# A change to a kernel

A Trainium2 kernel in raw Bass. Each change is traced through the code before it is run; then its result is given, and at the end why.

## The inputs

From the reference program:

~~~python
kernel_name = 'mk_vit_tower_cls_d1_tok_img512_r4_df463e'
~~~

The reference program's inputs, by name, type and shape:

~~~text
x: float32 [16, 1, 128, 128]
cls_tok: float32 [1, 1, 128]
L0_tok_W1_w: float32 [128, 256]
L0_tok_W1_b: float32 [128]
L0_tok_W1_sw: float32 [128, 256]
L0_tok_W1_sb: float32 [128]
L0_tok_W2_w: float32 [128, 256]
L0_tok_W2_b: float32 [128]
L0_tok_W2_sw: float32 [128, 256]
L0_tok_W2_sb: float32 [128]
L0_tok_W3_w: float32 [128, 128]
L0_tok_W3_b: float32 [128]
L0_tok_eps_in1: float32 [256]
L0_tok_eps_out1: float32 [128]
L0_tok_eps_in2: float32 [256]
L0_tok_eps_out2: float32 [128]
L0_attn_w_qkv: float32 [128, 384]
L0_attn_w_out: float32 [128, 128]
L0_attn_b_out: float32 [128]
L0_attn_norm_g: float32 [1, 8, 1, 1]
L0_attn_norm_b: float32 [1, 8, 1, 1]
L0_ffn_router_w: float32 [128, 8]
L0_ffn_w1: float32 [8, 128, 512]
L0_ffn_b1: float32 [8, 512]
L0_ffn_w2: float32 [8, 512, 128]
L0_ffn_b2: float32 [8, 128]
L0_ffn_gamma: float32 [8, 128]
L0_ffn_beta: float32 [8, 128]
~~~

## The kernel

This version passes the check below. Parts that the changes do not touch are left out, as marked.

~~~python
import math
from contextlib import ExitStack
import numpy as np
import concourse.bass as bass
from concourse import mybir
F32 = mybir.dt.float32
I32 = mybir.dt.int32
U32 = mybir.dt.uint32
ALU = mybir.AluOpType
ACT = mybir.ActivationFunctionType
AX = mybir.AxisListType
P = 128
IMAGES, SIDE, PATCH = 16, 128, 16
GRID = SIDE // PATCH
PATCHES = GRID * GRID
TOKENS = IMAGES * PATCHES
FEATURES = PATCH * PATCH
HALVES = FEATURES // P
TILES = TOKENS // P
CLS = TILES // 2
NT = TILES + 1
BANK = 512
CHUNKS = TOKENS // BANK
CT = TILES // CHUNKS
HEADS, HD = 8, 16
HP = HEADS // 2
KEYS = PATCHES + 1
GROUPS = 4
VW = 2 * HD + 2
SW = 28
GT = TILES // GROUPS
GI = IMAGES // GROUPS
EXPERTS, HIDDEN = 8, 512
FT = HIDDEN // P
CHUNK_AT = [0, CLS + 1]
ROUTED = [(0, CLS + 1), (CLS + 1, CLS + 1 + CT // 2), (CLS + 1 + CT // 2, NT)]
PARTS = len(ROUTED)
PART_AT, PART_T = [0, CLS + 1, CLS + 1 + CT // 2], [CT, CT // 2, CT // 2]
PATCH_TILE = [0, CT, CT + CT // 2]
PIECES = [(0, 2), (2, CLS + 1), (CLS + 1, CLS + 3), (CLS + 3, NT)]
K = 2
SEG = NT
ROW = P + 3
FIXED = 5
FREE = (K * (TOKENS + 1) + (EXPERTS - FIXED) * (P - 1)) // P
SLOTS = FIXED + FREE
LOCAL = 4
SENT = SLOTS - LOCAL
# ... lines 49 to 51 left out
NW, FIRST_ROWS, ROW_SEMS = 10, 7, 12
# ... lines 53 to 55 left out
BODY_COLS = [("w3T", P), ("b3", P), ("pos", P), ("ident", P), ("cls", P), ("wq", P), ("wk", P), ("wv", P),
             ("wout", P), ("bout", P), ("beta_rep", P), ("sel", NT), ("router", EXPERTS), ("mask", KEYS), ("inv_n", 1),
             ("par_scaled", 2), ("par", 2), ("g_tab", HP), ("b_tab", HP), ("b_col", 1)]
def columns(spec):
    at, found = 0, {}
# ... lines 61 to 65 left out
BODY_AT, BODY_W = columns(BODY_COLS)
def vit_tower(nc, patches, noise, body, b1, w1b1, w2, gb2, out):
    ctx = ExitStack()
    with ctx:
        def sb(name, shape, dtype=F32):
            return ctx.enter_context(nc.sbuf_tensor(name, shape, dtype))
        def sem(name):
            return ctx.enter_context(nc.semaphore(name))
        rows = nc.dram_tensor("rows", ((EXPERTS * SEG + 1) * P, ROW), F32, kind="Internal").ap()
# ... lines 75 to 79 left out
        body_sb = sb("body_sb", [P, BODY_W])
# ... lines 81 to 90 left out
        D = sb("D", [P, GROUPS, HP, GI, PATCHES])
        SQ = sb("SQ", [P, GROUPS, HP, GI, PATCHES])
# ... lines 93 to 105 left out
        zeros = sb("zeros", [P, P])
        h = sb("h", [P, NT, P])
        hb_cls = sb("hb_cls", [P, P])
        st = sb("st", [P, NT, 6])
        mv = sb("mv", [P, NT, 2])
# ... lines 111 to 116 stand in the diff
        qT = sb("qT", [P, IMAGES, PATCHES])
        kTm = sb("kTm", [P, IMAGES, 2, PATCHES])
        vb = sb("vb", [P, IMAGES, HP, VW])
        xnT_cls = sb("xnT_cls", [P, 1])
# ... lines 121 to 124 left out
        after = sb("after", [P, PATCHES])
# ... lines 126 to 128 left out
        pick = sb("pick", [P, SW])
# ... lines 130 to 147 left out
        x2k = sb("x2k", [P, NT, K, ROW])
        x2 = x2k[:, :, 0, 0:P]
        x2T = last_parts[:, 2 * TOKENS:3 * TOKENS]
        x2T_cls = sb("x2T_cls", [P, 1])
# ... lines 152 to 157 left out
        slot = sb("slot", [P, SLOTS])
        iota = sb("iota", [P, NT, EXPERTS])
        keep = [sb(f"keep{c}", [P, EXPERTS, b - a]) for c, (a, b) in enumerate(ROUTED)]
        beta_sel = sb("beta_sel", [P, NT, P])
        top = sb("top", [P, NT, 8])
        top_at = sb("top_at", [P, NT, 8], U32)
        dlt = sb("dlt", [P, NT])
        ex = sb("ex", [P, NT])
        den = sb("den", [P, NT])
        hot = sb("hot", [P, K, NT, EXPERTS])
        chosen = [sb(f"chosen{c}", [P, EXPERTS, b - a]) for c, (a, b) in enumerate(ROUTED)]
        upto_tile = [sb(f"upto_tile{c}", [P, EXPERTS, b - a]) for c, (a, b) in enumerate(ROUTED)]
# ... lines 170 to 183 left out
        gateT = sb("gateT", [P, P])
        moe_eps = sb("moe_eps", [P, 1])
        w2_all = sb("w2_all", [P, EXPERTS, FT, P])
        V_BANK = [4, 5, 4, 5]
        IN_BANK = [(0, 1), (5, 6)]
        Q_BANK, K_BANK, XN_BANK = [0, 0], [1, 1], [3, 3]
        WARM, KEEP_WARM, REWARM = 16, [11, 12, 2, 2, 5], 10
        TABLES = 8 + PARTS
        X2_BANK, LG_BANK, RANK_BANK, COUNT_BANK, GATE_BANK = [6, 0, 4], [7, 1, 5], [2, 3, 6], 0, 7
        SUMS_AT, MIX_AT = [0, 2, 16, 24], [4, 10, 18, 26]
        LN_TILES = [(CLS, CLS + 1), (0, CT), (CLS + 1, NT)]
        GROUP_AT = [CHUNK_AT[g // 2] + GT * (g % 2) for g in range(GROUPS)]
        LN2_TILES = [(CLS, CLS + 1)] + [(a, a + GT) for a in GROUP_AT]
        D_flat = D[:, :, :, :, :].rearrange("p g h i k -> p (g h i k)")
        packed = [(D_flat, last_parts)[b % 2][:, b // 2 * PACK:(b // 2 + 1) * PACK] for b in range(NW)]
        token_cols = SQ_flat[:, K * NT * P:(K + 1) * NT * P]
        picks = [x for x in (xT_oT[:, 0:NT * P], xn[:, :, :].rearrange("p t d -> p (t d)"), h[:, :, :].rearrange("p t d -> p (t d)"), xsT[:, :, :, :].rearrange("p i a r -> p (i a r)")[:, 0:NT * P])]
        SUM_BANK = [0, 1, 2, 3]
        back_sb = SQ_flat[:, 0:K * NT * P].rearrange("p (t k d) -> p t k d", k=K, d=P)
        xg = [sb(f"xg{b}", [P, ROW]) for b in range(SLOTS)]
# ... lines 204 to 209 left out
        z = [(kTm_flat, gT)[b // 16][:, b % 16 * P:(b % 16 + 1) * P] for b in range(SLOTS)]
# ... lines 211 to 215 left out
        ps = ctx.enter_context(nc.psum_tensor("ps", [P, 8, BANK], F32))
# ... lines 217 to 219 left out
        def bd(name, rows=P):
            a, b = BODY_AT[name]
            return body_sb[0:rows, a:b]
# ... lines 223 to 225 left out
        ident = bd("ident")
# ... lines 227 to 231 left out
        consts_set, pow_const = sem("consts_set"), sem("pow_const")
# ... lines 233 to 244 left out
        scores_ps, D_done, squared, o_ps, sums_ps, vsum_ps = (
            sem("scores_ps"), sem("D_done"), sem("squared"), sem("o_ps"), sem("sums_ps"), sem("vsum_ps"))
        head_steps, ss_done, sd_done, mixed_done, oT_ps, oT_done = (
            sem("head_steps"), sem("ss_done"), sem("sd_done"), sem("mixed_done"), sem("oT_ps"), sem("oT_done"))
        proj_ps, acc_done = sem("proj_ps"), sem("acc_done")
        ln2_stats, ln2_sd, ln2_rstd, x2_done = sem("ln2_stats"), sem("ln2_sd"), sem("ln2_rstd"), sem("x2_done")
        x2T_ps, x2T_done = sem("x2T_ps"), sem("x2T_done")
        x2T_cls_done, x2_twice = sem("x2T_cls_done"), sem("x2_twice")
        logits_ps, topped, top_index = (
            sem("logits_ps"), sem("topped"), sem("top_index"))
        dlt_done, exp_gate, den_done, gate_set = sem("dlt_done"), sem("exp_gate"), sem("den_done"), sem("gate_set")
        hot_done, chosen_done, upto_done, place_ps = sem("hot_done"), sem("chosen_done"), sem("upto_done"), sem("place_ps")
        place_done, row_at_done = sem("place_done"), sem("row_at_done")
        count_steps, slots_done = sem("count_steps"), sem("slots_done")
        gate_k_done, gates_done = sem("gate_k_done"), sem("gates_done")
        gateT_ps, gateT_done, beta_sel_done, beta_ps, base_done = (
            sem("gateT_ps"), sem("gateT_done"), sem("beta_sel_done"), sem("beta_ps"), sem("base_done"))
        zeros_set = sem("zeros_set")
        packed_up, tables_set, upto_set = sem("packed_up"), sem("tables_set"), sem("upto_set")
        dispatched, cls_dispatched = sem("dispatched"), sem("cls_dispatched")
        xg_loaded = [sem(f"xg_loaded{b}") for b in range(ROW_SEMS + LOCAL)]
# ... lines 266 to 282 left out
        def row_sem(j):
            return j if j < ROW_SEMS else j - ROW_SEMS if j < SENT else ROW_SEMS + j - SENT
        def row_loads(j):
            return 2 if ROW_SEMS <= j < SENT else 1
        def four_values(engine, table, s, top):
            return nc.values_load_multi_w_load_instructions(
                table[0:1, s // 4 * 4:min(s // 4 * 4 + 4, FREE)], engines=(engine,), min_val=0, max_val=top)[1]
        def load_rows(queue, j, tile_j):
            queue.wait_ge(cls_dispatched, 16 * K)
            queue.wait_ge(dispatched, 16 * K * TILES)
            if row_loads(j) > 1:
                queue.wait_ge(xg_loaded[row_sem(j)], 16)
            queue.dma_start(xg[j][:, :], rows.rearrange("(t p) d -> t p d", p=P)[bass.ds(tile_j, 1), :, :]
                            .rearrange("a p d -> (a p) d")).then_inc(xg_loaded[row_sem(j)], 16)
        def load_back(queue, n):
            a, b = PIECES[n]
            queue.wait_ge(z_sent, 16 * SENT)
# ... lines 300 to 303 left out
        def _(sp):
            sp.dma_start(noise_sb[:, NF0:NOISE_W], noise[:, NF0:NOISE_W]).then_inc(factors_in, 16)
            for k in range(2):
                sp.dma_start(noise_weights(noise_sb[:, 0:NF0])[:, :, k, :], noise_weights(noise[:, 0:NF0])[:, :, k, :]).then_inc(noise_in[k], 16)
                sp.dma_start(xT[:, k, :, :], patches[:, k, :, :]).then_inc(patches_in[k], 16)
            sp.dma_start(body_sb[:, :], body).then_inc(body_in, 16)
            sp.dma_start(w2_all[:, :, :, :], w2).then_inc(w2_loaded, 16)
            sp.wait_ge(w2_loaded, 16)
            sp.wait_ge(blank_set, 2)
            for e in range(EXPERTS):
                sp.dma_start(rows[0:EXPERTS * SEG * P, :].rearrange("(e p r) d -> e p (r d)", e=EXPERTS, p=P)[e],
                             blank[:, :, :].rearrange("p r d -> p (r d)")).then_inc(rows_blank, 16)
            sp.dma_start(rows[EXPERTS * SEG * P:(EXPERTS * SEG + 1) * P, :], blank[:, 0, :]).then_inc(rows_blank, 16)
            sp.wait_ge(zeros_set, 1)
            sp.dma_start(back.rearrange("(p n) d -> p n d", p=P), zeros[:, :].unsqueeze(1).to_broadcast([P, K * NT, P])).then_inc(back_blank, 16)
            sp.dma_start(pack[:, :, 0:HIDDEN + FT], w1b1).then_inc(packed_up, 16)
            sp.dma_start(pack[:, :, HIDDEN + FT:PACK],
                         gb2.rearrange("e g d -> e (g d)").unsqueeze(0).to_broadcast([P, EXPERTS, 2 * P])).then_inc(packed_up, 16)
            sp.wait_ge(packed_up, 32)
            sp.wait_ge(gT_done, 4)
            sp.wait_ge(o_ps, GROUPS - 1)
            sp.wait_ge(squared, GROUPS - 1)
            for j in range(FIXED):
                sp.dma_start(packed[j], pack[:, j, :]).then_inc(pack_loaded[j], 16)
            sp.wait_ge(rows_blank, 16 * (EXPERTS + 1))
            sp.wait_ge(tables_set, TABLES)
            sp.wait_ge(row_at_done, 1)
            sp.wait_ge(gate_set, 1)
            sp.wait_ge(x2_twice, 1)
            for k in range(K):
                row_k = sp.value_load(row_at[0:1, k, CLS:CLS + 1], min_val=0, max_val=EXPERTS * SEG * P - 1)
                sp.dma_start(rows[bass.ds(row_k, 1), :], x2k[0:1, CLS, k, :]).then_inc(cls_dispatched, 16)
            sp.wait_ge(slots_done, 2)
            experts, tiles = {}, {}
# ... lines 338 to 342 left out
            def tile_at(s):
                if s not in tiles:
                    for i, x in enumerate(four_values(mybir.EngineType.SP, tile_of, s, EXPERTS * SEG)):
                        tiles[s // 4 * 4 + i] = x
                return tiles[s]
            def load_pack(j):
                expert_j = expert_at(j - FIXED)
                if j >= NW:
                    sp.wait_ge(u_done, j - NW + 1)
                sp.dma_start(packed[j % NW], pack[:, bass.ds(expert_j, 1), :].rearrange("p a n -> p (a n)")
                             ).then_inc(pack_loaded[j % NW], 16)
# ... lines 354 to 367 stand in the diff
                sp.wait_ge(both_added, len(PIECES) // CHUNKS * (c + 1))
                store_stripe(sp, c, 0)
            sp.wait_ge(stored, 16 * 2 * CHUNKS)
            sp.wait_ge(cls_stored, 16)
# ... lines 372 to 377 stand in the diff
            nc.gpsimd.memset(blank[:, :, :], 0.0).then_inc(blank_set, 1)
            nc.gpsimd.iota(x2k[:, :, :, P].bitcast(U32), [[K, NT], [1, K]], 0, K * NT).then_inc(tables_set, 1)
            nc.gpsimd.iota(x2k[:, :, :, P + 2], [[P, NT], [0, K]], 0, 1, allow_small_or_imprecise_dtypes=True).then_inc(tables_set, 1)
            nc.gpsimd.iota(upto[:, :], [[1, P]], 0, -1, allow_small_or_imprecise_dtypes=True).then_inc(upto_set, 1)
            nc.gpsimd.memset(seg_at[:, :, :], 0.0).then_inc(upto_set, 1)
            nc.gpsimd.iota(thr[:, :, :], [[0, EXPERTS], [P, NT]], 0, 0, allow_small_or_imprecise_dtypes=True).then_inc(upto_set, 1)
            nc.gpsimd.memset(seg_tiles[:, 0:EXPERTS], float(SEG)).then_inc(upto_set, 1)
            nc.gpsimd.iota(slot[:, :], [[1, SLOTS]], 0, 0, allow_small_or_imprecise_dtypes=True).then_inc(tables_set, 1)
            nc.gpsimd.iota(iota[:, :, :], [[0, NT], [1, EXPERTS]], 0, 0, allow_small_or_imprecise_dtypes=True).then_inc(upto_set, 1)
            nc.gpsimd.memset(ones[:, :], 1.0).then_inc(tables_set, 1)
            for c in range(PARTS):
                nc.gpsimd.memset(keep[c][:, :, :], 1.0).then_inc(upto_set, 1)
            pool.wait_ge(upto_set, 5 + PARTS)
            nc.gpsimd.iota(seg_at[0:1, :, :], [[SEG * P, EXPERTS], [0, NT]], 0, 0, allow_small_or_imprecise_dtypes=True).then_inc(tables_set, 1)
            nc.gpsimd.memset(thr[:, 0:FIXED, 0:1], float(NOWHERE)).then_inc(tables_set, 1)
            nc.gpsimd.memset(seg_tiles[:, FIXED - 1:FIXED], float(SEG - 1)).then_inc(tables_set, 1)
            nc.gpsimd.tensor_scalar(upto[:, :], upto[:, :], 0.0, -1.0, ALU.is_gt, ALU.add).then_inc(tables_set, 1)
            for c in range(PARTS):
# ... lines 396 to 402 stand in the diff
                pool.wait_ge(x2_twice, c + 1)
                for k in range(K):
                    nc.gpsimd.indirect_dma_start(
                        rows, bass.IndirectOffsetOnAxis(ap=row_at[:, k, t:t + 1], axis=0), x2k[:, t, k, :], None,
                        bounds_check=EXPERTS * SEG * P - 1, oob_is_err=False).then_inc(dispatched, 16)
            pool.wait_ge(rows_blank, 16 * (EXPERTS + 1))
            pool.wait_ge(tables_set, TABLES)
# ... lines 410 to 415 stand in the diff
            dispatch(3, 0)
            dispatch(CLS + 1, 1)
            dispatch(CLS + 2, 1)
            dispatch(CLS + 3, 2)
            dispatch(CLS + 4, 2)
            pool.wait_ge(sums_ps, GROUPS)
            nc.gpsimd.iota(token_cols, [[1, NT * P]], 0, 0, allow_small_or_imprecise_dtypes=True).then_inc(token_cols_set, 1)
            pool.wait_ge(back_blank, 16)
            def with_bias(j):
# ... lines 425 to 428 left out
                nc.gpsimd.tensor_tensor(xgb[j % 3][:, :], xg[j][:, 0:P], packed[j % NW][:, HIDDEN + FT + P:PACK],
                                        ALU.add).then_inc(xgb_done, 1)
# ... lines 431 to 435 left out
            for j in range(SLOTS):
                with_bias(j)
                if 2 <= j < SENT + 2:
                    send(j - 2)
            pool.wait_ge(both_added, 2)
            nc.gpsimd.dma_start(out[:, 0:1, :].rearrange("t r d -> r t d"),
                                acc[0:1, CLS:CLS + 1, :].to_broadcast([1, IMAGES, P])).then_inc(cls_stored, 16)
        @block.scalar
        def _(act):
            act.wait_ge(zeros_set, 1)
            nc.scalar.activation(table_scrap[:, 0:1], zeros[:, 0:1], ACT.Sqrt)
# ... lines 447 to 476 left out
            nc.scalar.activation(v_cls_b[:, :], ps[:, 7, 2:3], ACT.Copy, scale=bd("b_col")).then_inc(cls_done, 1)
            nc.scalar.copy(q_cls[:, :], ps[:, 7, 1:2]).then_inc(cls_done, 1)
            act.wait_ge(cls_done, 1)
            act.wait_ge(tables_set, TABLES)
# ... lines 481 to 492 left out
            def copy_k(c):
                act.wait_ge(k_ps, c + 1)
                for a in range(2):
                    nc.scalar.activation(kTm[:, 8 * c:8 * (c + 1), a, :],
                                         ps[:, K_BANK[c], :].rearrange("p (i r) -> p i r", r=PATCHES), ACT.Copy,
                                         scale=bd("par_scaled")[:, a:a + 1]).then_inc(k_done, 1)
# ... lines 499 to 517 left out
            def copy_norm2(c):
                a = PATCH_TILE[c] * P
                act.wait_ge(x2T_ps, c + 2)
                nc.scalar.copy(x2T[:, a:a + PART_T[c] * P], ps[:, X2_BANK[c], 0:PART_T[c] * P]).then_inc(x2T_done, 1)
            def exp_gates(c):
                a, b = ROUTED[c]
                act.wait_ge(dlt_done, c + 1)
                nc.scalar.activation(ex[:, a:b], dlt[:, a:b], ACT.Exp).then_inc(exp_gate, 1)
# ... lines 526 to 568 left out
            for t in range(NT):
                last = nc.scalar.activation(beta_sel[0:E1, t, :], bd("beta_rep", E1), ACT.Copy, scale=bd("sel", E1)[:, t:t + 1])
# ... lines 571 to 604 left out
        def _(dve):
# ... lines 606 to 629 left out
            nc.vector.tensor_tensor(b_noisy[:, :], nz("sb"), fz("eo_col"), ALU.mult).then_inc(f_done, 1)
# ... lines 631 to 645 left out
            def stats(src, sem_done, n, tiles=LN_TILES):
# ... lines 647 to 650 left out
                for t in range(a, b):
                    last = nc.vector.bn_aggr(mv[:, t, :], st[:, t, :])
# ... lines 653 to 682 left out
            def mish_start(c):
# ... lines 684 to 688 left out
                nc.vector.scalar_tensor_tensor(out=n_sb[:, sl], in0=e_sb[:, sl], scalar=2.0, in1=e_sb[:, sl],
                                               op0=ALU.add, op1=ALU.mult).then_inc(mish_dve, 1)
                dve.wait_ge(mish_dve, 3 * c + 2)
                nc.vector.tensor_scalar(m_sb[:, last_half], n_sb[:, last_half], 2.0, None, ALU.add).then_inc(mish_dve, 1)
                dve.wait_ge(mish_dve, 3 * c + 3)
            def mish_end(c):
                sl = slice(c * BANK, (c + 1) * BANK)
                dve.wait_ge(gate_read, c + 1)
                nc.vector.tensor_tensor(gn_sb[:, sl], g_sb[:, sl], n_sb[:, sl], ALU.mult).then_inc(gn_done, 1)
                dve.wait_ge(gn_done, c + 1)
                nc.vector.tensor_tensor(gn_sb[:, sl], gn_sb[:, sl], r_sb[:, sl], ALU.mult).then_inc(gT_done, 1)
                dve.wait_ge(gT_done, 2 * c + 1)
                dve.wait_ge(inner_ps, c + 1)
                nc.vector.scalar_tensor_tensor(out=gT[:, sl], in0=ps[:, IN_BANK[c][1], :], scalar=b_noisy[:, 1:2],
                                               in1=gn_sb[:, sl], op0=ALU.add, op1=ALU.mult).then_inc(gT_done, 1)
            def embed(c):
                dve.wait_ge(h_ps, c + 1)
                nc.vector.tensor_tensor(h[:, CHUNK_AT[c]:CHUNK_AT[c] + CT, :],
                                        ps[:, 4 + c, :].rearrange("p (t d) -> p t d", d=P),
                                        posb[:, :].unsqueeze(1).to_broadcast([P, CT, P]), ALU.add).then_inc(h_done, 1)
                dve.wait_ge(h_done, c + 1)
                stats(h, (bn1_done, ln_stats), c + 1)
            def evict(g):
                dve.wait_ge(scores_ps, g + 1)
                dve.wait_ge(after_set, 8)
                nc.vector.tensor_tensor(
                    D[:, g, :, :, :], ps[:, 0:HP, 0:GI * PATCHES].rearrange("p h (i k) -> p h i k", k=PATCHES),
                    after[:, :].unsqueeze(1).unsqueeze(1).to_broadcast([P, HP, GI, PATCHES]), ALU.mult).then_inc(D_done, 1)
            def head_sums(g):
# ... lines 718 to 720 left out
                nc.vector.tensor_scalar(mu[:, g, :, :], sums, bd("inv_n"), None, ALU.mult).then_inc(head_steps, 1)
                dve.wait_ge(head_steps, SUMS_AT[g] + 1)
                nc.vector.tensor_tensor(m2[:, g, :, :], mu[:, g, :, :], sums, ALU.mult).then_inc(head_steps, 1)
                dve.wait_ge(head_steps, SUMS_AT[g] + 2)
                nc.vector.tensor_tensor(ss[:, g, :, :], squares, m2[:, g, :, :], ALU.subtract).then_inc(ss_done, 1)
            def mix(g):
# ... lines 727 to 733 left out
                nc.vector.tensor_tensor(tiles_of_heads(rg), tiles_of_heads(rs), per_head[0], ALU.mult).then_inc(head_steps, 1)
                dve.wait_ge(head_steps, MIX_AT[g] + 2)
                nc.vector.tensor_tensor(mg[:, g, :, :], mu[:, g, :, :], rg[:, g, :, :], ALU.mult).then_inc(head_steps, 1)
                nc.vector.tensor_tensor(
# ... lines 738 to 740 left out
                    rg[:, g, :, :].unsqueeze(3).to_broadcast([P, GT * HP, 2, HD]), ALU.mult).then_inc(head_steps, 1)
# ... lines 742 to 752 left out
                nc.vector.tensor_tensor(mixed[b][:, :, :], normed[b][:, :].rearrange("p (t d) -> p t d", d=P),
                                        shifted[b][:, :].rearrange("p (t d) -> p t d", d=P), ALU.add).then_inc(mixed_done, 1)
# ... lines 755 to 759 left out
            nc.vector.tensor_copy(h[0:1, CLS, :], bd("cls", 1)).then_inc(consts_set, 1)
            nc.vector.tensor_tensor(hb_cls[0:1, :], bd("cls", 1), bd("bout", 1), ALU.add).then_inc(consts_set, 1)
# ... lines 762 to 765 left out
            nc.vector.tensor_tensor(posb[:, :], bd("pos"), bd("b3"), ALU.add).then_inc(consts_set, 1)
# ... lines 767 to 776 left out
            nc.vector.tensor_tensor(acc[0:1, CLS, :], ps[0:1, 7, P:2 * P], hb_cls[0:1, :], ALU.add).then_inc(acc_done, 1)
            dve.wait_ge(after_set, 8)
            nc.vector.scalar_tensor_tensor(out=tab[:, :], in0=ps[:, 7, P:2 * P], scalar=n_col[:, 0:1], in1=bd("bout"),
                                           op0=ALU.mult, op1=ALU.add).then_inc(tab_set, 1)
# ... lines 781 to 787 left out
            def residual_sums(g):
                at = GROUP_AT[g]
                dve.wait_ge(proj_ps, g + 2)
                nc.vector.tensor_tensor(acc[:, at:at + GT, :], ps[:, 6 + g % 2, GT * P:2 * GT * P].rearrange("p (t d) -> p t d", d=P),
                                        h[:, at:at + GT, :], ALU.add).then_inc(acc_done, 1)
# ... lines 793 to 796 left out
            def choose(c):
                a, b = ROUTED[c]
                n = b - a
# ... lines 800 to 810 stand in the diff
                dve.wait_ge(top_index, b)
                nc.vector.tensor_tensor(hot[:, :, a:b, :], iota[:, a:b, :].unsqueeze(1).to_broadcast([P, K, n, EXPERTS]),
                                        top_at[:, a:b, 0:K].rearrange("p t k -> p k t").unsqueeze(3).to_broadcast([P, K, n, EXPERTS]), ALU.is_equal
                                        ).then_inc(hot_done, 1)
                dve.wait_ge(hot_done, [1, 3, 4][c])
                if c == 0:
                    nc.vector.tensor_scalar(hot[:, :, CLS, :], hot[:, :, CLS, :], ident[:, 0:1], None, ALU.mult).then_inc(hot_done, 1)
                    dve.wait_ge(hot_done, 2)
                nc.vector.tensor_tensor(chosen[c][:, :, :].rearrange("p e t -> p t e"), hot[:, 0, a:b, :], hot[:, 1, a:b, :], ALU.add
                                        ).then_inc(chosen_done, 1)
                dve.wait_ge(chosen_done, c + 1)
                nc.vector.tensor_tensor_scan(upto_tile[c][:, :, :].rearrange("p e t -> p (e t)"), keep[c][:, :, :].rearrange("p e t -> p (e t)"),
                                             chosen[c][:, :, :].rearrange("p e t -> p (e t)"), 0.0, ALU.mult, ALU.add
                                             ).then_inc(upto_done, 1)
            def gates(c):
                a, b = ROUTED[c]
                dve.wait_ge(exp_gate, c + 1)
                nc.vector.tensor_scalar(den[:, a:b], ex[:, a:b], 1.0, None, ALU.add).then_inc(den_done, 1)
                dve.wait_ge(den_done, 2 * c + 1)
                nc.vector.reciprocal(x2k[:, a:b, 0, P + 1], den[:, a:b]).then_inc(den_done, 1)
                dve.wait_ge(den_done, 2 * c + 2)
                nc.vector.tensor_tensor(x2k[:, a:b, 1, P + 1], ex[:, a:b], x2k[:, a:b, 0, P + 1], ALU.mult).then_inc(gate_set, 1)
            def places(c):
                a, b = ROUTED[c]
                n = b - a
                dve.wait_ge(place_ps, c + 1)
                nc.vector.tensor_tensor(hot_place[:, :, a:b, :], hot[:, :, a:b, :],
                                        ps[:, RANK_BANK[c], 0:EXPERTS * n].rearrange("p (e t) -> p t e", t=n).unsqueeze(1).to_broadcast([P, K, n, EXPERTS]),
                                        ALU.mult).then_inc(place_done, 1)
                dve.wait_ge(place_done, c + 1)
                with nc.allow_low_precision(reason="one term of each sum is not zero, a whole number below 2 ** 14"):
                    nc.vector.tensor_reduce(row_at[:, :, a:b], hot_place[:, :, a:b, :], AX.X, ALU.add).then_inc(row_at_done, 1)
            def slot_tiles():
                def step(n):
                    dve.wait_ge(count_steps, n)
                dve.wait_ge(place_ps, PARTS + 1)
# ... lines 847 to 849 left out
                nc.vector.tensor_reduce(tiles_of[:, :], over[:, :, :], AX.X, ALU.add).then_inc(count_steps, 1)
                step(2)
                nc.vector.tensor_tensor_scan(tiles_upto[:, :], ones[:, 0:EXPERTS], tiles_of[:, :], 0.0, ALU.mult, ALU.add
# ... lines 853 to 859 left out
                nc.vector.tensor_reduce(expert_f[:, :], past[:, :, :], AX.X, ALU.add).then_inc(count_steps, 1)
                nc.vector.tensor_tensor(skipped[:, :, :], past[:, :, :],
                                        spare[:, 0:EXPERTS - 1].unsqueeze(1).to_broadcast([P, FREE, EXPERTS - 1]), ALU.mult
# ... lines 863 to 865 left out
                nc.vector.tensor_reduce(tile_f[:, :], skipped[:, :, :], AX.X, ALU.add).then_inc(count_steps, 1)
                step(8)
                nc.vector.tensor_tensor(tile_f[:, :], tile_f[:, :], slot[:, 1:FREE + 1], ALU.add).then_inc(count_steps, 1)
# ... lines 869 to 879 left out
            evict(2)
            normalise_group(1)
            evict(3)
# ... lines 883 to 891 stand in the diff
            normalise_group(2)
            residual_sums(3)
            choose(1)
            normalise_group(3)
            rank_tables(1)
            gates(1)
            places(1)
            choose(2)
            rank_tables(2)
            gates(2)
            places(2)
            dve.wait_ge(gate_set, PARTS)
            for k in range(K):
                nc.vector.tensor_tensor(gate_k[:, k, :, :], hot[:, k, :, :],
                                        x2k[:, :, k, P + 1:P + 2].to_broadcast([P, NT, EXPERTS]), ALU.mult).then_inc(gate_k_done, 1)
            dve.wait_ge(gate_k_done, 2)
            nc.vector.tensor_tensor(gate[:, :, :], gate_k[:, 0, :, :], gate_k[:, 1, :, :], ALU.add).then_inc(gates_done, 1)
            slot_tiles()
            dve.wait_ge(beta_ps, 1)
            for c in range(CHUNKS):
                at = CHUNK_AT[c]
                nc.vector.tensor_tensor(acc[:, at:at + CT, :], acc[:, at:at + CT, :],
                                        ps[:, [1, 2][c], :].rearrange("p (t d) -> p t d", d=P), ALU.add).then_inc(base_done, 1)
            nc.vector.tensor_tensor(acc[0:1, CLS, :], acc[0:1, CLS, :], ps[0:1, 5, 0:P], ALU.add).then_inc(base_done, 1)
# ... lines 916 to 918 left out
            def statistics(j):
                dve.wait_ge(y_ps, j + 1)
                dve.wait_ge(xgb_done, j + 1)
                nc.vector.tensor_tensor(y[j % 2][:, :], ps[:, 6 + j % 2, 0:P], xgb[j % 3][:, :], ALU.add).then_inc(y_done, 1)
# ... lines 923 to 926 left out
            def weighted(j):
# ... lines 928 to 930 left out
                nc.vector.scalar_tensor_tensor(out=u[j % 2][:, :], in0=y[j % 2][:, :], scalar=ymv[j % 2][:, 0:1],
                                               in1=packed[j % NW][:, HIDDEN + FT:HIDDEN + FT + P], op0=ALU.subtract, op1=ALU.mult
                                               ).then_inc(y_gain, 1)
                dve.wait_ge(y_sd, j + 1)
                nc.vector.reciprocal(yrs[j % 2][:, :], ysd[j % 2][:, :]).then_inc(y_rs, 1)
# ... lines 936 to 941 stand in the diff
                dve.wait_ge(xg_loaded[row_sem(j)], 16 * row_loads(j))
                nc.vector.tensor_scalar(picks[n], token_cols, xg[j][:, P + 2:P + 3], None, ALU.is_equal).then_inc(picked, 1)
            turned(0)
            for j in range(SLOTS + 2):
                if j + 1 < SLOTS:
                    turned(j + 1)
                if j >= 2:
# ... lines 949 to 956 stand in the diff
                dve.wait_ge(back_in[n], 16)
                if k > 0:
                    dve.wait_ge(first_added, n + 1)
                nc.vector.tensor_tensor(acc[:, a:b, :], acc[:, a:b, :], back_sb[:, a:b, k, :], ALU.add
                                        ).then_inc((first_added, second_added)[k], 1)
            def summed(n):
# ... lines 963 to 965 left out
                nc.vector.tensor_tensor(acc[:, a:b, :], acc[:, a:b, :],
                                        ps[:, SUM_BANK[n], 0:(b - a) * P].rearrange("p (t d) -> p t d", d=P), ALU.add
# ... lines 968 to 974 left out
        def _(pe):
            mm = nc.tensor.matmul
            def project(c, k, done):
                for half in range(HALVES):
                    last = mm(ps[:, IN_BANK[c][k], :], w_noisy[:, 2 * k + half, :], xT[:, c, half, :],
                              start=(half == 0), stop=(half == HALVES - 1))
                last.then_inc(done, 1)
            pe.wait_ge(zeros_set, 1)
            for n in range(WARM):
                mm(ps[:, 6, 0:P], zeros[:, :], zeros[:, :], start=True, stop=True)
# ... lines 985 to 995 left out
            def class_token():
                pe.wait_ge(body_in, 16)
                pe.wait_ge(xn_done, 1)
                nc.tensor.transpose(ps[:, 7, 0:1], xn[0:1, CLS, :], ident[0:1, 0:1]).then_inc(xnT_ps, 1)
# ... lines 1000 to 1003 left out
                mm(ps[:, 7, 2:3], bd("wv"), xnT_cls[:, :], start=True, stop=True).then_inc(cls_ps, 1)
            def class_rows():
                pe.wait_ge(cls_done, 3)
                pe.wait_ge(tables_set, TABLES)
# ... lines 1008 to 1011 left out
            def embed(c):
# ... lines 1013 to 1016 left out
                for t in range(CT * c, CT * (c + 1)):
                    last = mm(ps[:, 4 + c, (t % CT) * P:(t % CT + 1) * P], gT[:, t * P:(t + 1) * P], bd("w3T"),
                              start=True, stop=True)
                last.then_inc(h_ps, 1)
            def cls_column():
                pe.wait_ge(x2_done, 1)
                pe.wait_ge(acc_done, 3)
                nc.tensor.transpose(ps[:, LG_BANK[0], BANK - 1:BANK], x2[0:1, CLS, :], ident[0:1, 0:1]).then_inc(x2T_ps, 1)
            def turn_norm(c):
                if c == 1:
                    pe.wait_ge(D_done, 2)
                for t in range(CT * c, CT * (c + 1)):
                    pe.wait_ge(xn_done, t + 2)
                    last = nc.tensor.transpose(ps[:, XN_BANK[c], (t % CT) * P:(t % CT + 1) * P], xn[:, CHUNK_AT[c] + t % CT, :], ident)
                last.then_inc(xnT_ps, 1)
            def queries(c):
                pe.wait_ge(xnT_done, c + 2)
                pe.wait_ge(*[(gT_done, 2), (D_done, 2)][c])
                mm(ps[:, Q_BANK[c], :], bd("wq"), xsT[:, 8 * c:8 * (c + 1), 0, :], start=True, stop=True).then_inc(q_ps, 1)
            def keys(c):
                mm(ps[:, K_BANK[c], :], bd("wk"), xsT[:, 8 * c:8 * (c + 1), 0, :], start=True, stop=True).then_inc(k_ps, 1)
            def values(g):
# ... lines 1039 to 1045 left out
                for i in range(GI):
                    last = mm(ps[:, V_BANK[g], i * P:(i + 1) * P],
                              xsT[:, GI * g + i, :, :].rearrange("p a r -> p (a r)"), bd("wv"), start=True, stop=True)
                last.then_inc(v_ps, 1)
            def scores(g):
# ... lines 1051 to 1054 left out
                for i in range(GI):
                    n = GI * g + i
                    for h_ in range(HP):
                        rows = slice(32 * h_, 32 * (h_ + 1))
                        last = mm(ps[:, h_, i * PATCHES:(i + 1) * PATCHES], kTm[rows, n, :, :], qT[rows, n, :],
                                  start=True, stop=True)
                last.then_inc(scores_ps, 1)
            def sum_values(g):
# ... lines 1063 to 1074 left out
                if g == 3:
                    pe.wait_ge(top_index, ROUTED[0][1])
                for i in range(GI):
                    n = GI * g + i
                    mm(ps[PATCHES * (i % 2):PATCHES * (i % 2 + 1), 6 + g % 2, i // 2 * P:(i // 2 + 1) * P], after[:, :],
                       vb[:, n, :, 0:2 * HD], start=True, stop=True)
# ... lines 1081 to 1100 stand in the diff
                    for h_ in range(HP):
                        at = GT * HP * VW + (i // 2 * HP + h_) * SW
                        last = mm(ps[PATCHES * (i % 2):PATCHES * (i % 2 + 1), 4 + g % 2, at:at + SW], SQ[:, g, h_, i, :], pick[:, :],
                                  start=True, stop=True)
                last.then_inc(sums_ps, 1)
            def turn_mixed(g):
                pe.wait_ge(mixed_done, g + 1)
                for t in range(GT):
                    last = nc.tensor.transpose(ps[:, 4 + g % 2, (GT + t) * P:(GT + t + 1) * P], mixed[g % 2][:, t, :], ident)
                last.then_inc(oT_ps, 1)
            def output(g):
                pe.wait_ge(oT_done, g + 1)
                for t in range(GT):
                    last = mm(ps[:, 6 + g % 2, (GT + t) * P:(GT + t + 1) * P], oT[:, (g * GT + t) * P:(g * GT + t + 1) * P], bd("wout"),
                              start=False, stop=(t == GT - 1))
                last.then_inc(proj_ps, 1)
            def turn_norm2(c):
# ... lines 1118 to 1121 left out
                for i in range(PART_T[c]):
                    t = PART_AT[c] + i
                    pe.wait_ge(x2_done, PATCH_TILE[c] + i + 2)
                    last = nc.tensor.transpose(ps[:, X2_BANK[c], i * P:(i + 1) * P], x2[:, t, :], ident)
                last.then_inc(x2T_ps, 1)
# ... lines 1127 to 1141 stand in the diff
                to = ps[:, RANK_BANK[c], 0:EXPERTS * n]
                if c == 0:
                    pe.wait_ge(D_done, GROUPS)
                mm(to, ones[:, :], seg_at[:, :, 0:n], start=True, stop=False)
                for p in range(c):
# ... lines 1147 to 1152 stand in the diff
                mm(to, ones[:, :], upto_tile[c][:, :, :].rearrange("p e t -> p (e t)"), start=False, stop=True).then_inc(place_ps, 1)
            keep_warm(KEEP_WARM[0], 2)
            embed(0)
            keep_warm(KEEP_WARM[1], 2)
# ... lines 1157 to 1168 left out
            weigh(0)
            sum_squares(0)
            sum_values(0)
            weigh(1)
# ... lines 1173 to 1176 left out
            turn_mixed(0)
            keys(1)
            output(0)
            turn_mixed(1)
            values(2)
            output(1)
            values(3)
            scores(2)
            cls_column()
# ... lines 1186 to 1208 stand in the diff
                          start=(c == 0), stop=(c == PARTS - 1))
            last.then_inc(place_ps, 1)
            pe.wait_ge(gates_done, 1)
            nc.tensor.transpose(ps[0:E1, GATE_BANK, 0:P], gate[:, :, :].rearrange("p t e -> p (t e)"), ident).then_inc(gateT_ps, 1)
            pe.wait_ge(gateT_done, 1)
            pe.wait_ge(beta_sel_done, 1)
            for c in range(CHUNKS):
                mm(ps[:, [1, 2][c], :], gateT[0:E1, :], beta_sel[0:E1, CHUNK_AT[c]:CHUNK_AT[c] + CT, :].rearrange("p t d -> p (t d)"),
                   start=True, stop=True)
            mm(ps[0:1, 5, 0:P], gateT[0:E1, 0:1], beta_sel[0:E1, CLS, :], start=True, stop=True).then_inc(beta_ps, 1)
            def turn_slots(j):
# ... lines 1220 to 1222 left out
                nc.tensor.transpose(ps[:, j % 2, 0:P], xg[j][:, 0:P], ident).then_inc(xgT_ps, 1)
            def first_product(j):
# ... lines 1225 to 1228 left out
                for f in range(FT):
                    last = mm(ps[:, 2 + 2 * (j % 2) + f // 2, f % 2 * P:(f % 2 + 1) * P], packed[j % NW][:, f * P:(f + 1) * P],
                              xgT[j % 2][:, :], start=True, stop=True)
                    if f % 2 == 1:
                        last.then_inc(hid_ps, 1)
            w2_experts = {}
            def second_product(j):
                if j < FIXED:
                    expert_j = j
                else:
                    if j not in w2_experts:
                        for i, x in enumerate(four_values(mybir.EngineType.PE, expert_of, j - FIXED, EXPERTS - 1)):
# ... lines 1241 to 1244 left out
                for f in range(FT):
                    pe.wait_ge(hid_done, FT * j + f + 1)
                    last = mm(ps[:, 6 + j % 2, 0:P], hid[j % 2][:, f, :],
                              w2_all[:, bass.ds(expert_j, 1), f, :].rearrange("p a n -> p (a n)"),
                              start=(f == 0), stop=(f == FT - 1))
                last.then_inc(y_ps, 1)
# ... lines 1251 to 1263 left out
            pe.wait_ge(hid_done, FT * SLOTS)
            for n in range(LOCAL):
                pe.wait_ge(picked, n + 1)
                pe.wait_ge(z_done, SENT + n + 1)
                for m, (a, b) in enumerate(PIECES):
                    for t in range(a, b):
                        last = mm(ps[:, SUM_BANK[m], (t - a) * P:(t - a + 1) * P], picks[n][:, t * P:(t + 1) * P], z[SENT + n],
                                  start=(n == 0 and t == a), stop=(n == LOCAL - 1 and t == b - 1))
                    if n == LOCAL - 1:
                        last.then_inc(picked_sums, 1)
# ... lines 1274 to 1293 left out
def kernel(**inputs):
# ... lines 1295 to 1313 left out
    body = pack(BODY_COLS, dict(
# ... lines 1315 to 1319 left out
        router=a["L0_ffn_router_w"], g_tab=head_table(norm_g), b_tab=head_table(norm_b),
# ... lines 1321 to 1337 left out
~~~

## The check

Each version is built for the chip and then run in the instruction-level simulator with its race detector on. The run must end, and the outputs must be finite and agree with the reference within bounds. A version can fail by a data race, a semaphore race, a deadlock, NaN or inf, wrong values, a read of memory that it has not written, or a refusal by the build. The simulator fills memory that was never written with NaN and refuses most reads of bytes that still belong to an earlier tile.

## Change 1, to the kernel above

~~~diff
--- before.py
+++ after.py
@@ -111,6 +111,7 @@
         ln_dev = sb("ln_dev", [P, NT])
         rstd = sb("rstd", [P, NT])
         e_base = sb("e_base", [P, NT])
+        minus_one = sb("minus_one", [P, NT])
         ln_eps = sb("ln_eps", [P, 2])
         xn = sb("xn", [P, NT, P])
         xsT = sb("xsT", [P, IMAGES, 2, PATCHES])
@@ -354,14 +355,15 @@
             for j in range(FIXED, FIRST_ROWS):
                 load_pack(j)
             tile_at(FIRST_ROWS - FIXED)
+            for j in range(SENT, SLOTS):
+                tile_at(j - FIXED)
+            for j in range(SENT, SLOTS):
+                load_rows(sp, j, tile_at(j - FIXED))
             sp.wait_ge(xg_loaded[row_sem(2)], 16)
             for j in range(FIRST_ROWS, SLOTS):
                 if j < SENT:
                     load_rows(sp, j, tile_at(j - FIXED))
                 load_pack(j)
-                if FIRST_ROWS <= j < FIRST_ROWS + LOCAL:
-                    local = SENT + j - FIRST_ROWS
-                    load_rows(sp, local, tile_at(local - FIXED))
             for n in range(len(PIECES)):
                 load_back(sp, n)
             for c in range(CHUNKS):
@@ -372,6 +374,7 @@
         @block.gpsimd
         def _(pool):
             nc.gpsimd.memset(e_base[:, :], math.e).then_inc(pow_const, 1)
+            nc.gpsimd.memset(minus_one[:, :], -1.0).then_inc(pow_const, 1)
             nc.gpsimd.iota(after_raw[:, :], [[1, PATCHES]], 0, -1, allow_small_or_imprecise_dtypes=True).then_inc(after_iota, 1)
             nc.gpsimd.iota(n_raw[:, :], [[0, 1]], 2, 1, allow_small_or_imprecise_dtypes=True).then_inc(after_iota, 1)
             nc.gpsimd.memset(vb[:, :, :, :], 0.0).then_inc(vb_zero, 1)
@@ -396,7 +399,7 @@
                 nc.gpsimd.memset(keep[c][:, :, 0:1], 0.0).then_inc(tables_set, 1)
             pool.wait_ge(blank_set, 1)
             nc.gpsimd.memset(blank[:, :, P:P + 1].bitcast(U32), SKIP).then_inc(blank_set, 1)
-            pool.wait_ge(pow_const, 1)
+            pool.wait_ge(pow_const, 2)
             def dispatch(t, c):
                 pool.wait_ge(row_at_done, c + 1)
                 pool.wait_ge(gate_set, c + 1)
@@ -410,6 +413,13 @@
             pool.wait_ge(dlt_done, 1)
             nc.gpsimd.tensor_tensor(ex[:, ROUTED[0][0]:ROUTED[0][1]], e_base[:, ROUTED[0][0]:ROUTED[0][1]], dlt[:, ROUTED[0][0]:ROUTED[0][1]],
                                     ALU.pow).then_inc(exp_gate, 1)
+            a, b = ROUTED[0]
+            pool.wait_ge(exp_gate, 1)
+            nc.gpsimd.tensor_scalar(den[:, a:b], ex[:, a:b], 1.0, None, ALU.add).then_inc(den_done, 1)
+            pool.wait_ge(den_done, 1)
+            nc.gpsimd.tensor_tensor(x2k[:, a:b, 0, P + 1], den[:, a:b], minus_one[:, a:b], ALU.pow).then_inc(den_done, 1)
+            pool.wait_ge(den_done, 2)
+            nc.gpsimd.tensor_tensor(x2k[:, a:b, 1, P + 1], ex[:, a:b], x2k[:, a:b, 0, P + 1], ALU.mult).then_inc(gate_set, 1)
             dispatch(0, 0)
             dispatch(1, 0)
             dispatch(2, 0)
@@ -800,11 +810,11 @@
                 dve.wait_ge(logits_ps, c + 1)
                 dve.wait_ge(tables_set, TABLES)
                 for t in range(a, b):
-                    nc.vector.max(top[:, t, :], ps[:, LG_BANK[c], t * EXPERTS:(t + 1) * EXPERTS]).then_inc(topped, 1)
+                    nc.vector.max(top[:, t, :], ps[:, LG_BANK[c], (t - a) * SW:(t - a) * SW + EXPERTS]).then_inc(topped, 1)
                 dve.wait_ge(topped, b)
                 nc.vector.tensor_tensor(dlt[:, a:b], top[:, a:b, 1], top[:, a:b, 0], ALU.subtract).then_inc(dlt_done, 1)
                 for t in range(a, b):
-                    nc.vector.max_index(top_at[:, t, :], top[:, t, :], ps[:, LG_BANK[c], t * EXPERTS:(t + 1) * EXPERTS]).then_inc(top_index, 1)
+                    nc.vector.max_index(top_at[:, t, :], top[:, t, :], ps[:, LG_BANK[c], (t - a) * SW:(t - a) * SW + EXPERTS]).then_inc(top_index, 1)
             def rank_tables(c):
                 a, b = ROUTED[c]
                 n = b - a
@@ -883,9 +893,8 @@
             choose(0)
             rank_tables(0)
             head_sums(2)
+            places(0)
             mix(2)
-            places(0)
-            gates(0)
             head_sums(3)
             mix(3)
             residual_sums(2)
@@ -936,6 +945,7 @@
                 dve.wait_ge(y_rs, j + 1)
                 dve.wait_ge(y_gain, j + 1)
                 nc.vector.tensor_tensor(yg[j % 2][:, :], yrs[j % 2][:, :], xg[j][:, P + 1:P + 2], ALU.mult).then_inc(u_done, 1)
+            PICK_AT = [0, 0, 1, 17]
             def pick_rows(n):
                 j = SENT + n
                 dve.wait_ge(token_cols_set, 1)
@@ -949,8 +959,9 @@
                     statistics(j - 2)
                 if j >= 2:
                     weighted(j - 2)
-                if j in (8, 11, 14, 17):
-                    pick_rows((8, 11, 14, 17).index(j))
+                for n in range(LOCAL):
+                    if j == PICK_AT[n]:
+                        pick_rows(n)
             dve.wait_ge(base_done, 3)
             def reloaded(n, k):
                 a, b = PIECES[n]
@@ -1081,20 +1092,21 @@
                 pe.wait_ge(tab_set, 1)
                 mm(ps[:, 6 + g % 2, GT * P:2 * GT * P], ident, tab[:, :].unsqueeze(1).to_broadcast([P, GT, P]),
                    start=True, stop=False).then_inc(vsum_ps, 1)
-            def weigh(g):
+            def weigh(g, lo=0, hi=GI):
                 pe.wait_ge(D_done, g + 1)
                 pe.wait_ge(v_done, 2 * (g + 1))
                 if g == 1:
                     pe.wait_ge(h_done, 2)
                 if g >= 2:
                     pe.wait_ge(oT_done, g - 1)
-                for i in range(GI):
+                for i in range(lo, hi):
                     n = GI * g + i
                     for h_ in range(HP):
                         at = (i // 2 * HP + h_) * VW
                         last = mm(ps[PATCHES * (i % 2):PATCHES * (i % 2 + 1), 4 + g % 2, at:at + VW], D[:, g, h_, i, :], vb[:, n, h_, :],
                                   start=True, stop=True)
-                last.then_inc(o_ps, 1)
+                if hi == GI:
+                    last.then_inc(o_ps, 1)
             def sum_squares(g):
                 pe.wait_ge(squared, g + 1)
                 for i in range(GI):
@@ -1127,15 +1139,15 @@
             def route(c):
                 pe.wait_ge(x2T_done, c + 1)
                 pe.wait_ge(x2T_cls_done, 1)
+                router_wide = body_sb[:, BODY_AT["router"][0]:BODY_AT["router"][0] + SW]
                 for i in range(PART_T[c]):
-                    t = PART_AT[c] + i
                     at = (PATCH_TILE[c] + i) * P
-                    last = mm(ps[:, LG_BANK[c], t * EXPERTS:(t + 1) * EXPERTS], x2T[:, at:at + P], bd("router"), start=True, stop=True)
+                    last = mm(ps[:, LG_BANK[c], i * SW:(i + 1) * SW], x2T[:, at:at + P], router_wide, start=True, stop=True)
                 if c == 0:
-                    mm(ps[:, LG_BANK[c], CLS * EXPERTS:(CLS + 1) * EXPERTS], zeros[:, :], bd("router"), start=True, stop=True)
-                    last = mm(ps[0:1, LG_BANK[c], CLS * EXPERTS:(CLS + 1) * EXPERTS], x2T_cls[:, :], bd("router"), start=True, stop=True)
+                    mm(ps[:, LG_BANK[c], CLS * SW:(CLS + 1) * SW], zeros[:, :], router_wide, start=True, stop=True)
+                    last = mm(ps[0:1, LG_BANK[c], CLS * SW:(CLS + 1) * SW], x2T_cls[:, :], router_wide, start=True, stop=True)
                 last.then_inc(logits_ps, 1)
-            def rank(c):
+            def rank_bases(c):
                 a, b = ROUTED[c]
                 pe.wait_ge(tables_set, TABLES)
                 n = b - a
@@ -1147,6 +1159,9 @@
                     pe.wait_ge(upto_done, p + 1)
                     mm(to, ones[:, :], upto_tile[p][:, :, ROUTED[p][1] - ROUTED[p][0] - 1:ROUTED[p][1] - ROUTED[p][0]].to_broadcast([P, EXPERTS, n]),
                        start=False, stop=False)
+            def rank(c):
+                a, b = ROUTED[c]
+                to = ps[:, RANK_BANK[c], 0:EXPERTS * (b - a)]
                 pe.wait_ge(chosen_done, c + 1)
                 mm(to, upto[:, :], chosen[c][:, :, :].rearrange("p e t -> p (e t)"), start=False, stop=False)
                 pe.wait_ge(upto_done, c + 1)
@@ -1186,23 +1201,27 @@
             keep_warm(KEEP_WARM[4], 6)
             scores(3)
             turn_norm2(0)
+            weigh(2, 0, GI // 2)
             route(0)
-            weigh(2)
+            weigh(2, GI // 2, GI)
             sum_squares(2)
+            rank_bases(0)
+            rank(0)
             sum_values(2)
             weigh(3)
-            rank(0)
             sum_squares(3)
+            turn_mixed(2)
             sum_values(3)
-            turn_mixed(2)
             output(2)
             turn_mixed(3)
             output(3)
             turn_norm2(1)
             route(1)
+            rank_bases(1)
             turn_norm2(2)
             rank(1)
             route(2)
+            rank_bases(2)
             rank(2)
             for c in range(PARTS):
                 last = mm(ps[:, COUNT_BANK, 0:EXPERTS], ones[:, :], upto_tile[c][:, :, ROUTED[c][1] - ROUTED[c][0] - 1],
~~~

### Trace

1. The diff, in order.
   - New SBUF `minus_one` [P, NT].
   - SP loads rows 19..22 before the row loop.
   - Pool gets a second memset on `pow_const`, and its wait rises to 2.
   - Pool takes over part 0's gates: `den`, `x2k` column P+1, and `exp_gate`, `den_done`, `gate_set`.
   - `max` and `max_index` read logits at a stride of SW = 28.
   - DVE loses `gates(0)`, and `places(0)` moves before `mix(2)`.
   - `PICK_AT` = [0, 0, 1, 17].
   - PE: `weigh` splits, the router operand becomes 28 wide, `rank` splits into `rank_bases` and `rank`, and `turn_mixed(2)` moves before `sum_values(3)`.

2. Constants: TOKENS 1024, TILES 8, CLS 4, NT 9, ROUTED (0,5), (5,7), (7,9). FREE = (2050 + 381)//128 = 18, so SLOTS = 23 and SENT = 19. `minus_one` adds 36 bytes per partition, which is small.

3. SP. Rows 19..22 use `row_sem` 12..15 with one load each, into separate `xg[j]`. `tile_at` 14..17 reads groups 12..15 and 16..17 of a table of 18. `load_rows` waits for `cls_dispatched` and all of `dispatched`. Nothing before these loads waits on `u_done`, since the earlier `load_pack(j)` calls have j < NW = 10. There is no cycle with DVE's early picks, which need only these loads and `token_cols_set`.

4. Picks. `picks[0]` lies over `xT_oT`, whose late reader is `output(g)`. `residual_sums(3)` waits `proj_ps` 5, so `output(3)` has ended before DVE reaches j = 0. `xn` is read by the much earlier `turn_norm`. `h` is read by `residual_sums` on DVE itself, and DVE then waits for its own later `topped` increments in `choose(1)`. The fourth pick stays at 17. Any aliases in the left-out lines 204 to 209 and 211 to 215 cannot be judged. `picked` counts 1..4 on DVE in order.

5. Wide logits. `router_wide` starts at router and takes 20 columns of the next entry, mask, if `columns` packs in list order; its body is left out. `body_sb` is loaded whole. Outputs reach column 4·28 + 28 = 140 of bank 7 for part 0, and 56 for the others, clear of column 511 used by `cls_column`. The reads at `(t - a) * SW` match: part 0 has `PART_AT` 0 with CLS at index 4, and parts 1 and 2 start at a = 5 and 7. Only the first 8 of each 28 columns are read. The layout agrees.

6. PE order. `rank_bases(0)` waits `D_done` 4, and `evict(3)` precedes `choose(0)` on DVE, so bank 2 is free. `rank(0)` needs `chosen_done` 1 and `upto_done` 1 from `rank_tables(0)`, which precedes `head_sums(2)`. DVE's `places(0)` then needs `place_ps` 1, which PE gives after `sum_squares(2)`. PE does not wait on `mix(2)` before that point, so no cycle appears. `turn_mixed(2)` waits `mixed_done` 3, from `mix(2)`. That needs nothing from `sum_values(3)` in the printed lines. `rank_bases(1)` opens bank 3 before `turn_norm2(2)`, which writes bank 4, so the accumulation group survives. The halves of `weigh(2)` increment `o_ps` once, because only `hi == GI` does so.

7. Pool's new instructions: `tensor_scalar` add, `tensor_tensor` pow and mult, all on SBUF fp32. Pow is already used on this engine. `minus_one` is covered by `pool.wait_ge(pow_const, 2)`, and only Pool's two memsets add to that semaphore in the printed lines.

8. Removed block: DVE's `gates(0)` carried `dve.wait_ge(exp_gate, 1)`. Did anything lean on it? It stood before `choose(1)`. `choose(1)` raises `dlt_done` to 2, and ACT's `exp_gates(1)` waits for exactly that (`act.wait_ge(dlt_done, c + 1)`) before incrementing `exp_gate`. The removed wait therefore put ACT's increment after Pool's.

9. Does another path still order them? After `pool.wait_ge(dlt_done, 1)`, Pool signals through `exp_gate`, `den_done`, `gate_set`, then `dispatched` and later semaphores. `dispatched` is awaited by `load_rows` at 16·K·TILES, which is after every part. SP waits on `gate_set`, but its later signals do not feed DVE before `choose(1)`. The DVE calls between `choose(0)` and `choose(1)` take PE, ACT and DVE semaphores in the printed lines. ACT lines 526 to 568 are left out, so a wait there cannot be excluded, but none is printed.

10. Consequence on `exp_gate`: Pool's new `pool.wait_ge(exp_gate, 1)` is meant for its own pow. With Pool's pow slow, DVE may finish `choose(1)` and ACT may add the first 1. Pool's wait then passes on ACT's increment, and the add reads `ex[:, 0:5]` while the pow may still be writing. Consecutive Pool instructions are not a barrier between the eight cores in the Trainium skill's GPSIMD page, and Bass requires same-engine waits often. In any case, the wait can be met by two unordered increments.

11. Consequence on `den_done`: `gates(1)` starts after `exp_gate` 2, which does need Pool's pow plus ACT's. It then increments `den_done`. Pool's own add may still be pending, so `pool.wait_ge(den_done, 1)` or the wait for 2 can be met by DVE's increment. DVE's own wait for 3 is exact, since 2 + 1 must all arrive.

12. Consequence on `gate_set`: DVE's part 1 increment comes after `den_done` 4, hence after Pool's reciprocal but not after Pool's mult. SP's `sp.wait_ge(gate_set, 1)` and Pool's `dispatch(0, 0)` wait for 1 can then be met by DVE's increment, leaving SP's read of `x2k[0:1, CLS, 1, :]` unordered with Pool's mult. `dve.wait_ge(gate_set, PARTS)` is a total of 3 and is safe.

13. Weighing. Values, banks and progress look sound, and in ordinary timing Pool is far ahead, so the numbers would come out right. What does not hold is the meaning of three semaphores now incremented by two engines with no order between them. The earliest is `exp_gate`. A detector working from ordering rather than timing should report a semaphore race; the data race on `x2k` follows from the same gap. The remaining doubt is an unseen wait on ACT.

Verdict before the run: it fails with a semaphore race (chance of passing: 17 in 100).

### Result

The version failed with a semaphore race.

~~~text
SemaphoreRace: Activation (I-1088) increments semaphore 175:exp_gate from 1 to 2 and is not ordered after Pool (I-724)'s wait for it >= 1, which can be met by Pool (I-722) (incremented it to 1) and also by this update: on hardware the wait may pass after either.
~~~

## Trying a fix

Step 8 found this fault. I-722 is Pool's pow, I-724 is Pool's wait before its add, and I-1088 is Activation's exponential of part 1. Steps 11 and 12 name the same slip on `den_done` and `gate_set`; DVE waiting for `gate_set` 1 before `choose(1)` covers all three.

~~~diff
--- before.py
+++ after.py
@@ -901,4 +901,5 @@
             normalise_group(2)
             residual_sums(3)
+            dve.wait_ge(gate_set, 1)
             choose(1)
             normalise_group(3)
~~~

Pool's first `gate_set` increment follows its waits on `exp_gate` and `den_done`. With DVE held there, `dlt_done` 2, Activation's exponential and DVE's `gates(1)` all follow it. Later `gate_set` increments then follow the one that SP counted. Pool needs only `dlt_done` 1 from `choose(0)`, and the removed `gates(0)` already waited for Pool earlier, so a deadlock is unlikely. The early picks over left-out aliases remain the main risk of a hidden second fault. Chance of passing: 85 in 100.

The patched version passed the check.

The run confirms that the added wait removes the reported race and that no second fault appears, though the patched version was not run on a chip. It cures the fault: the missing order now exists for all three semaphores. The price is that DVE may not start `choose(1)` before Pool's part 0 mult has ended. A semaphore of Pool's own for those four steps could also mend it, if every wait and count on the three shared semaphores were changed to match.

## Why change 1 failed

The deciding rule is that an increment which a wait for at least a count did not count, and by which that wait could also be met, must be ordered after that wait, or after the increments that it counted. The message reports the missing order after the wait; the race check accepts the second order as well. A chip's semaphore is likewise only a count. Before the change, `dve.wait_ge(exp_gate, c + 1)` in `gates(0)`, on DVE's queue ahead of `choose(1)`, supplied that order. By the code, DVE's `gate_set` could release SP's read of `x2k` before Pool's mult: possible harm, not run.

The trace in hindsight. The forecast before the first run was right. Step 8 decided it, and step 10 then named the wait. The Pool-core statement in step 10 does not bear on this case: every operand starts at partition 0, so each core rereads the partitions it wrote itself. Step 9 rested on ACT lines left out, and the message settles it: no ordering was there. Steps 4 and 5 also leaned on left-out lines, and "Pool is far ahead" in step 13 was a guess. Step 13's "now incremented by two engines" is new only for `den_done` and `gate_set`; Pool and ACT already shared `exp_gate`. The faults of steps 11 and 12 on those two were not reported. The patched version has neither, since DVE's increments there follow Pool's part 0 `gate_set`.

To carry over. When a wait is moved or removed, list every engine that increments the semaphores involved. For each wait for at least a count that remains, check that every increment it does not count, and by which it could also be met, is still ordered after that wait, or after the increments that it counts; the removed wait may have been what ordered it.
